# A change to a kernel

A Trainium2 kernel in Tile for eight cores. Each change is traced through the code before it is run; then its result is given, and at the end why.

## The inputs

From the reference program:

~~~python
kernel_name = 'mk_decoder_preln_d1_seqx_r4_4f6002'
~~~

The reference program's inputs, by name, type and shape, before any split over the cores:

~~~text
x: bfloat16 [4, 512, 256]
ctx_1024: bfloat16 [4, 64, 256]
L0_attn_Wq: bfloat16 [256, 256]
L0_attn_bq: bfloat16 [256]
L0_attn_Wk: bfloat16 [256, 256]
L0_attn_bk: bfloat16 [256]
L0_attn_Wv: bfloat16 [256, 256]
L0_attn_bv: bfloat16 [256]
L0_attn_Wo: bfloat16 [256, 256]
L0_attn_bo: bfloat16 [256]
L0_xattn_Wq: bfloat16 [256, 256]
L0_xattn_bq: bfloat16 [256]
L0_xattn_Wk: bfloat16 [256, 256]
L0_xattn_bk: bfloat16 [256]
L0_xattn_Wv: bfloat16 [256, 256]
L0_xattn_bv: bfloat16 [256]
L0_xattn_Wo: bfloat16 [256, 256]
L0_xattn_bo: bfloat16 [256]
L0_ffn_gate_w: bfloat16 [256, 32]
L0_ffn_shared_gate_w: bfloat16 [256, 512]
L0_ffn_shared_up_w: bfloat16 [256, 512]
L0_ffn_shared_down_w: bfloat16 [512, 256]
L0_ffn_routed_gate_w: bfloat16 [32, 256, 512]
L0_ffn_routed_up_w: bfloat16 [32, 256, 512]
L0_ffn_routed_down_w: bfloat16 [32, 512, 256]
~~~

## The kernel

This version passes the check below.

~~~python
import numpy as np
from concourse import bass, mybir
from concourse.kernels.custom_comms.mesh import tile_mesh_allgather_device
bf = mybir.dt.bfloat16
f16 = mybir.dt.float16
f32 = mybir.dt.float32
i32 = mybir.dt.int32
u32 = mybir.dt.uint32
ALU = mybir.AluOpType
ACT = mybir.ActivationFunctionType
AX = mybir.AxisListType
GROUPS = [list(range(8))]
BIG = 20000.0
CAP = 128
def input_shard_spec():
    return {
        "x": (("core_a", "core_b"), None, None),
        "ctx_1024": (("core_a", "core_b"), None, None),
    }
def _tables():
    p = np.arange(128)
    h = np.zeros((128, 348), np.float16)
    e = np.arange(32)
    h[:, 316:348] = 1024 * (e % 4) + 128 * (e // 4)
    h[:, 0:128] = np.eye(128)
    h[:, 128:160] = np.arange(32)
    h[:, 160:168] = np.arange(8)[None, :] * 128 + p[:, None]
    h[112:, 185] = BIG
    h[:, 188:316] = np.arange(1, 129)
    koh = np.zeros((16, 512), np.float16)
    blkind = np.zeros((128, 4, 128), np.float16)
    for kt in range(4):
        row = 8 * (kt // 2) + p // 16
        koh[row, kt * 128 + p] = 1
        blkind[p, kt, row] = 1
    koh[0] = 1
    q = np.arange(256)
    blkq = 8 * (q // 128) + (q % 128) // 16
    pen = (-BIG * (np.arange(16)[:, None] > blkq[None, :])).astype(np.float16)
    g = np.zeros((128, 128 + 512 + 256 + 8), np.float16)
    g[:, 0:128] = p[:, None] < p[None, :]
    g[:, 128:640] = blkind.reshape(128, 512)
    g[:16, 640:896] = pen < 0
    g[:, 896:904] = p[:, None] // 16 == np.arange(8)[None, :]
    core = np.zeros((8, 128, 9), np.float32)
    core[:, :, 0:8] = np.arange(8)[None, :] <= np.arange(8)[:, None, None]
    core[:, :, 8] = 4.0 * np.arange(8)[:, None]
    sel = np.zeros((16, 8, 128), np.float16)
    for i in range(16):
        sel[i, i // 2, 64 * (i % 2):64 * (i % 2) + 64] = 1
    return {"sel": sel, "first": h, "second": g, "koh": koh, "pen": pen, "core": core}
def kernel(tc, ins, outs):
    nc = tc.nc
    V, S, G, PE, SP = nc.vector, nc.scalar, nc.gpsimd, nc.tensor, nc.sync
    out = outs[0]
    T = {k: nc.inline_tensor(v, name="tb_" + k) for k, v in _tables().items()}
    with (
        tc.sbuf_pool(name="cst", bufs=1) as cp,
        tc.sbuf_pool(name="wk", bufs=2) as wk,
        tc.psum_pool(name="ps", bufs=3) as pp,
    ):
        def bank(tag, dt=f32):
            bufs = {"a": 2, "b": 2, "c": 2, "o0": 1, "o1": 1}[tag]
            n = 512 if dt == f32 else 1024
            return pp.tile([128, n], dt, name="bk" + tag, tag=tag, bufs=bufs)
        def load(name, shape, dt, src, eng=None):
            tl = cp.tile(shape, dt, name=name)
            (eng or SP).dma_start(out=tl[:], in_=src)
            return tl
        S.preload_act_table_set("exp_and_others")
        warm = cp.tile([128, 512], f16, name="warm")
        V.memset(warm[:], 0.0)
        wps = bank("b")
        for i in range(9):
            PE.matmul(wps[:], lhsT=warm[:, 0:128], rhs=warm[:], start=True, stop=True)
        X = cp.tile([128, 2, 2, 256], bf, name="X")
        xv = ins["x"][0].rearrange("(t p two) d -> p t two d", t=2, two=2)
        W = {}
        def load_w(a, m, eng):
            W[a, m] = load(f"w_{a}{m}", [128, 2, 256], bf, ins[f"L0_{a}_{m}"].rearrange("(c p) i -> p c i", p=128), eng)
        SP.dma_start(out=X[:, 0], in_=xv[:, 0])
        first = load("first", [128, 348], f16, T["first"][:], S)
        base32 = first[:, 316:348]
        SP.dma_start(out=X[:, 1], in_=xv[:, 1])
        load_w("attn", "Wk", S)
        load_w("attn", "Wq", SP)
        load_w("attn", "Wv", S)
        ident16 = first[:, 0:128]
        iota32 = first[:, 128:160]
        tokid = first[:, 160:168]
        negz = first[:, 184:186]
        iota128 = first[:, 188:316]
        ident32 = cp.tile([128, 128], f32, name="ident32")
        V.tensor_copy(ident32[:], ident16)
        identb = cp.tile([128, 128], bf, name="identb")
        G.tensor_copy(identb[:], ident16)
        bcol = {}
        for a in ("attn", "xattn"):
            for m in ("bk", "bq", "bv"):
                tb = cp.tile([128, 2], bf, name=f"bb_{a}{m}")
                G.dma_start(out=tb[:], in_=ins[f"L0_{a}_{m}"].rearrange("(c p) -> p c", p=128))
                tl = cp.tile([128, 2], f32, name=f"b_{a}{m}")
                G.tensor_scalar_mul(tl[:], tb[:], 0.25 if m == "bq" else 1.0)
                bcol[a, m] = tl
        brow = {}
        for a in ("attn", "xattn"):
            tl = cp.tile([128, 256], bf, name=f"bo_{a}")
            G.dma_start(out=tl[:], in_=ins[f"L0_{a}_bo"][:].partition_broadcast(128))
            brow[a] = tl
        Qp = cp.tile([128, 2, 8, 256], f16, name="Qp")
        Kst = cp.tile([128, 8, 512], f16, name="Kst")
        V.memset(Qp[64:128, 0], 0.0)
        G.memset(Qp[0:64, 1], 0.0)
        for e in range(2):
            SP.dma_start(out=Qp[64 * e:64 * e + 16, e], in_=T["pen"][:].unsqueeze(1).broadcast_to((16, 8, 256)))
            SP.dma_start(out=Kst[64 * e:64 * e + 16], in_=T["koh"][:].unsqueeze(1).broadcast_to((16, 8, 512)))
        sel = cp.tile([128, 8, 128], f16, name="sel")
        G.memset(sel[:], 0.0)
        SP.dma_start(out=sel[0:16], in_=T["sel"][:])
        nmt = cp.tile([128, 2, 128], f16, name="nmt")
        G.memset(nmt[:], 0.0)
        NM = cp.tile([128, 2, 8, 128], f16, name="NM")
        G.memset(NM[:], 0.0)
        negz32 = cp.tile([128, 2], f32, name="negz32")
        G.tensor_copy(negz32[:], negz)
        def stats(src):
            n = len(src)
            st = wk.tile([128, n, 6], f32, name=f"st{n}", bufs=4)
            mv = wk.tile([128, n, 2], f32, name=f"mv{n}", bufs=4)
            for t in range(n):
                V.bn_stats(st[:, t, :], src[t])
                V.bn_aggr(mv[:, t, :], st[:, t, :])
            yield mv
            ve = wk.tile([128, n], f32, name=f"ve{n}", bufs=4)
            V.tensor_scalar(ve[:], mv[:, :, 1], 1e-5, 256.0, ALU.add, ALU.mult)
            y = wk.tile([128, n], f32, name=f"ry{n}", bufs=4)
            V.tensor_scalar(y[:].bitcast(i32), ve[:].bitcast(i32), -0.5, 1597463007.0, ALU.mult, ALU.add)
            a = wk.tile([128, n], f32, name=f"ra{n}", bufs=4)
            for c in (3.0, 12.0):
                if n == 1:
                    V.scalar_tensor_tensor(a[:], y[:], ve[:], y[:], ALU.mult, ALU.mult)
                else:
                    V.tensor_tensor(a[:], y[:], ve[:], ALU.mult)
                    V.tensor_tensor(a[:], a[:], y[:], ALU.mult)
                V.scalar_tensor_tensor(y[:], a[:], -c, y[:], ALU.add, ALU.mult)
            return mv, y
        def layernorm(src, h):
            mv, r = yield from stats(src)
            for t in range(len(src)):
                V.tensor_scalar(h[:, t, :], src[t], mv[:, t, 0:1], r[:, t:t + 1], ALU.subtract, ALU.mult)
            return mv, r
        def weight_t(a, m, scale=1.0):
            wt = cp.tile([128, 2, 256], bf, name=f"wt_{a}{m}")
            ps = bank("b", bf)
            for ic in range(2):
                for oc in range(2):
                    PE.transpose(ps[:, ic * 256 + oc * 128: ic * 256 + oc * 128 + 128], W[a, m][:, oc, ic * 128:(ic + 1) * 128], identb[:])
            S.activation(wt[:].rearrange("p c o -> p (c o)"), ps[:, 0:512], ACT.Copy, scale=scale)
            return wt
        WkT = weight_t("attn", "Wk")
        WqT = weight_t("attn", "Wq", 0.25)
        WvT = weight_t("attn", "Wv")
        hT = [cp.tile([128, 2, 2, 2, 128], f16, name=f"h1T{z}") for z in range(2)]
        for t in range(2):
            h1 = wk.tile([128, 2, 256], f32, name="h1")
            for _ in layernorm([X[:, t, 0], X[:, t, 1]], h1):
                pass
            ps = bank("a")
            for ic in range(2):
                for two in range(2):
                    PE.transpose(ps[:, (2 * ic + two) * 128:(2 * ic + two + 1) * 128], h1[:, two, ic * 128:(ic + 1) * 128], ident32[:])
            p4 = ps[:].rearrange("p (c w q) -> p c (w q)", c=2, w=2)
            S.activation(hT[0][:, :, t].rearrange("p c w q -> p c (w q)"), p4, ACT.Copy)
            V.tensor_tensor(hT[1][:, :, t].rearrange("p c w q -> p c (w q)"), p4, hT[0][:, :, t].rearrange("p c w q -> p c (w q)"), ALU.subtract)
        par = PE.partition_id() % 2
        kd = nc.dram_tensor("kd", [2, 128, 3, 512], f16)
        qd = nc.dram_tensor("qd", [2, 128, 3, 256], f16)
        khl = cp.tile([128, 2, 3, 512], f16, name="khl")
        qhl = cp.tile([128, 2, 3, 256], f16, name="qhl")
        for oc in range(2):
            psk = bank("b")
            for t in range(2):
                n = 0
                for ic in range(2):
                    for hl in range(2):
                        PE.matmul(psk[:, t * 256:(t + 1) * 256], lhsT=WkT[:, ic, oc * 128:(oc + 1) * 128], rhs=hT[hl][:, ic, t].rearrange("p w q -> p (w q)"), start=n == 0, stop=n == 3)
                        n += 1
            psq = bank("a")
            n = 0
            for ic in range(2):
                for hl in range(2):
                    PE.matmul(psq[:, 0:256], lhsT=WqT[:, ic, oc * 128:(oc + 1) * 128], rhs=hT[hl][:, ic, :, bass.ds(par, 1), :].rearrange("p t o q -> p t (o q)"), start=n == 0, stop=n == 3)
                    n += 1
            S.activation(khl[:, oc, 0], psk[:], ACT.Identity, bias=bcol["attn", "bk"][:, oc:oc + 1])
            S.activation(qhl[:, oc, 1], psq[:, 0:256], ACT.Identity, bias=bcol["attn", "bq"][:, oc:oc + 1])
            V.scalar_tensor_tensor(khl[:, oc, 1], psk[:], bcol["attn", "bk"][:, oc:oc + 1], khl[:, oc, 0], ALU.add, ALU.subtract)
            V.tensor_copy(khl[:, oc, 2], khl[:, oc, 0])
            V.scalar_tensor_tensor(qhl[:, oc, 0], psq[:, 0:256], bcol["attn", "bq"][:, oc:oc + 1], qhl[:, oc, 1], ALU.add, ALU.subtract)
            V.tensor_copy(qhl[:, oc, 2], qhl[:, oc, 1])
            SP.dma_start(out=kd[oc], in_=khl[:, oc])
            SP.dma_start(out=qd[oc], in_=qhl[:, oc])
        for oc in range(2):
            for e in range(2):
                SP.dma_start(out=Kst[64 * e + 16:64 * e + 64, 4 * oc:4 * oc + 4], in_=kd[oc].rearrange("(i e d) r f -> e (d r) i f", e=2, d=16)[e])
            for e in range(2):
                SP.dma_start(out=Qp[64 * e + 16:64 * e + 64, e, 4 * oc:4 * oc + 4], in_=qd[oc].rearrange("(i e d) r f -> e (d r) i f", e=2, d=16)[e])
        pid = SP.partition_id()
        Xo = cp.tile([128, 2, 1, 256], bf, name="Xo")
        SP.dma_start(out=Xo[:], in_=xv[:, :, bass.ds(pid % 2, 1), :])
        second = load("second", [128, 904], f16, T["second"][:])
        tri16 = second[:, 0:128]
        blkind = second[:, 128:640].rearrange("p (k b) -> p k b", k=4)
        cmask = second[:, 640:896]
        hmask = second[:, 896:904]
        load_w("attn", "Wo", SP)
        load_w("xattn", "Wk", SP)
        load_w("xattn", "Wv", SP)
        ctxs = load("ctxs", [64, 256], bf, ins["ctx_1024"][0])
        load_w("xattn", "Wq", SP)
        load_w("xattn", "Wo", SP)
        gatew = load("gatew", [128, 2, 32], bf, ins["L0_ffn_gate_w"].rearrange("(c p) e -> p c e", p=128))
        core = load("core", [128, 9], f32, T["core"][bass.ds(pid, 1)].rearrange("o p t -> (o p) t"))
        rle = core[:, 0:8]
        c4 = core[:, 8:9]
        sg = load("sg", [128, 2, 512], bf, ins["L0_ffn_shared_gate_w"].rearrange("(c p) e -> p c e", p=128))
        su = load("su", [128, 2, 512], bf, ins["L0_ffn_shared_up_w"].rearrange("(c p) e -> p c e", p=128))
        sd = load("sd", [128, 4, 256], bf, ins["L0_ffn_shared_down_w"].rearrange("(c p) e -> p c e", p=128))
        rg = load("rg", [128, 4, 2, 512], bf, ins["L0_ffn_routed_gate_w"][bass.ds(pid * 4, 4)].rearrange("e (c p) i -> p e c i", p=128))
        ru = load("ru", [128, 4, 2, 512], bf, ins["L0_ffn_routed_up_w"][bass.ds(pid * 4, 4)].rearrange("e (c p) i -> p e c i", p=128))
        rd = load("rd", [128, 4, 4, 256], bf, ins["L0_ffn_routed_down_w"][bass.ds(pid * 4, 4)].rearrange("e (c p) i -> p e c i", p=128))
        Va = cp.tile([128, 4, 16, 17], f16, name="Va")
        G.memset(Va[:, :, :, 16:17], 1.0)
        for t in range(2):
            psv = bank("a")
            for two in range(2):
                n = 0
                for ic in range(2):
                    for hl in range(2):
                        PE.matmul(psv[:, two * 256:(two + 1) * 256], lhsT=hT[hl][:, ic, t, two, :], rhs=WvT[:, ic, :], start=n == 0, stop=n == 3)
                        n += 1
            V.tensor_copy(Va[:, 2 * t:2 * t + 2, :, 0:16], psv[:].rearrange("p (t h d) -> p t h d", t=2, h=16))
        psb = bank("a")
        for kt in range(4):
            PE.matmul(psb[:, 0:272], lhsT=blkind[:, kt, :], rhs=Va[:, kt].rearrange("p h d -> p (h d)"), start=kt == 0, stop=kt == 3)
        Vb = cp.tile([128, 272], f16, name="Vb")
        S.activation(Vb[:], psb[:, 0:272], ACT.Copy)
        SV = cp.tile([128, 2, 272], f32, name="SV")
        for t in range(2):
            pss = bank("a")
            PE.matmul(pss[:, 0:272], lhsT=cmask[:, t * 128:(t + 1) * 128], rhs=Vb[:], start=True, stop=True)
            S.activation(SV[:, t, :], pss[:, 0:272], ACT.Copy)
        def out_const(a, wt):
            bvb = cp.tile([128, 2, 128], bf, name="bvb" + a)
            for ic in range(2):
                G.tensor_scalar(bvb[:, ic, :], ones16[:], bcol[a, "bv"][:, ic:ic + 1], None, ALU.mult)
            ps = bank("c")
            for ic in range(2):
                PE.matmul(ps[:, 0:256], lhsT=bvb[:, ic, :], rhs=wt[:, ic, :], start=ic == 0, stop=ic == 1)
            r = cp.tile([128, 256], f32, name="oc" + a)
            V.tensor_tensor(r[:], ps[:, 0:256], brow[a][:], ALU.add)
            return r
        ones16 = cp.tile([128, 128], f16, name="ones16")
        G.memset(ones16[:], 1.0)
        WoT = weight_t("attn", "Wo")
        XkT = weight_t("xattn", "Wk")
        XvT = weight_t("xattn", "Wv")
        XqT = weight_t("xattn", "Wq", 0.25)
        XoT = weight_t("xattn", "Wo")
        oc1 = out_const("attn", WoT)
        oc2 = out_const("xattn", XoT)
        xb = cp.tile([128, 2, 256], f32, name="xb")
        for t in range(2):
            G.tensor_tensor(xb[:, t], Xo[:, t, 0], oc1[:], ALU.add)
        cT = cp.tile([128, 2, 2, 64], bf, name="cT")
        psc = bank("b", bf)
        for ic in range(2):
            PE.transpose(psc[:, ic * 64:ic * 64 + 64], ctxs[:, ic * 128:(ic + 1) * 128], identb[0:64, 0:64])
        for r in range(2):
            V.tensor_copy(cT[:, :, r, :], psc[:, 0:128].rearrange("p (c k) -> p c k", c=2))
        psk = bank("b")
        for oc in range(2):
            for ic in range(2):
                PE.matmul(psk[:, oc * 64:oc * 64 + 64], lhsT=XkT[:, ic, oc * 128:(oc + 1) * 128], rhs=cT[:, ic, 0, :], start=ic == 0, stop=ic == 1)
        k2s = cp.tile([128, 2, 2, 64], f16, name="k2s")
        K2 = cp.tile([128, 2, 2, 8, 64], f16, name="K2")
        for oc in range(2):
            S.activation(k2s[:, 0, oc], psk[:, oc * 64:oc * 64 + 64], ACT.Identity, bias=bcol["xattn", "bk"][:, oc:oc + 1])
            V.scalar_tensor_tensor(k2s[:, 1, oc], psk[:, oc * 64:oc * 64 + 64], bcol["xattn", "bk"][:, oc:oc + 1], k2s[:, 0, oc], ALU.add, ALU.subtract)
            for hl in range(2):
                G.tensor_tensor(K2[:, hl, oc], k2s[:, hl, oc].unsqueeze(1).broadcast_to((128, 8, 64)), hmask.unsqueeze(2).broadcast_to((128, 8, 64)), ALU.mult)
        V2 = cp.tile([128, 8, 2, 17], f16, name="V2")
        G.memset(V2[:], 0.0)
        G.memset(V2[0:64, :, 0, 16:17], 1.0)
        G.memset(V2[64:128, :, 1, 16:17], 1.0)
        psv = bank("b")
        for ic in range(2):
            PE.matmul(psv[:, 0:256], lhsT=cT[:, ic].rearrange("p r k -> p (r k)"), rhs=XvT[:, ic, :], start=ic == 0, stop=ic == 1)
        pv4 = psv[:, 0:256].rearrange("p (j e d) -> p j e d", j=8, e=2)
        for e in range(2):
            V.tensor_copy(V2[64 * e:64 * e + 64, :, e, 0:16], pv4[64 * e:64 * e + 64, :, e, :])
        x1 = cp.tile([128, 2, 256], f32, name="x1")
        x1b = cp.tile([128, 2, 256], f32, name="x1b")
        x2 = cp.tile([128, 2, 256], f32, name="x2")
        x3 = cp.tile([128, 2, 256], f32, name="x3")
        h3 = cp.tile([128, 2, 256], f32, name="h3")
        h3T = cp.tile([128, 2, 2, 128], f16, name="h3T")
        eix = cp.tile([128, 2, 8], u32, name="eix")
        meta = cp.tile([128, 2, 8], u32, name="meta")
        yall = cp.tile([128, 2, 8, 256], bf, name="yall")
        agx = [nc.dram_tensor(f"agx{t}", [1024, 256], bf) for t in range(2)]
        ret = [nc.dram_tensor(f"ret{t}", [4, 8, 128, 256], bf) for t in range(2)]
        xs = [cp.tile([128, 256], bf, name=f"xs{t}") for t in range(2)]
        gsum = cp.tile([128, 32], f32, name="gsum")
        psg = bank("c")
        for ic in range(2):
            PE.matmul(psg[:, 0:32], lhsT=ones16[:], rhs=gatew[:, ic, :], start=ic == 0, stop=ic == 1)
        V.tensor_scalar(gsum[:], psg[:, 0:32], -1.0, None, ALU.mult)
        O = [bank("o0"), bank("o1")]
        def max_units():
            late = None
            for t in range(2):
                q = slice(128 * t, 128 * t + 128)
                for g in range(4):
                    mx = wk.tile([128, 2, 2], f32, name="mx", bufs=3)
                    for u in range(2 + 2 * t):
                        if t == 0:
                            j = 2 * g + u
                            s0 = bank("a")
                            for e in range(2):
                                PE.matmul(s0[:, e * 256:(e + 1) * 256], lhsT=Qp[:, e, j, q], rhs=Kst[:, j, 0:256], start=True, stop=True)
                            V.reduce_max(mx[:, u, :], s0[:].rearrange("p (e k) -> p e k", e=2), axis=AX.X)
                        else:
                            j, e = 2 * g + u // 2, u % 2
                            s1 = bank("a")
                            PE.matmul(s1[:], lhsT=Qp[:, e, j, q], rhs=Kst[:, j, :], start=True, stop=True)
                            V.reduce_max(mx[:, u // 2, e:e + 1], s1[:], axis=AX.X)
                        if late:
                            late()
                            late = None
                        yield
                    V.tensor_scalar(NM[:, t, 2 * g:2 * g + 2, 0:128:64], mx[:], -1.0, negz32[:, t:t + 1], ALU.mult, ALU.min)
                    def late(t=t, g=g, q=q):
                        ps = bank("c" if t == 0 else "b", f16)
                        for i in range(2):
                            PE.transpose(ps[:, i * 128:(i + 1) * 128], NM[:, t, 2 * g + i, :], ident16)
                        for e in range(2):
                            S.activation(Qp[64 * e:64 * e + 1, e, 2 * g:2 * g + 2, q], ps[64 * e:64 * e + 1, 0:256].rearrange("p (j q) -> p j q", j=2), ACT.Copy)
            late()
            yield
        def attention_units():
            pv = None
            for t in range(2):
                q = slice(128 * t, 128 * t + 128)
                for j in range(8):
                    for e in ((None,), (0, 1))[t]:
                        b = bank("b")
                        if t == 0:
                            b4 = b[:].rearrange("p (k e q) -> p k e q", k=2, e=2)
                            for n in range(4):
                                PE.matmul(b4[:, n % 2, n // 2], lhsT=Kst[:, j, (n % 2) * 128:(n % 2) * 128 + 128], rhs=Qp[:, n // 2, j, q], start=n == 0, stop=n == 3)
                        else:
                            for kt in range(4):
                                PE.matmul(b[:, kt * 128:(kt + 1) * 128], lhsT=Kst[:, j, kt * 128:(kt + 1) * 128], rhs=Qp[:, e, j, q], start=kt == 0, stop=kt == 3)
                        pT = wk.tile([128, 512], f16, name="pT", bufs=3)
                        S.activation(pT[:], b[:], ACT.Exp)
                        if pv:
                            pv()
                        def pv(t=t, j=j, e=e, pT=pT):
                            for ee in (0, 1) if t == 0 else (e,):
                                h = 2 * j + ee
                                nk = 2 + 2 * t
                                for kt in range(nk):
                                    c = kt * 256 + ee * 128 if t == 0 else kt * 128
                                    PE.matmul(O[t][:, h * 17:h * 17 + 17], lhsT=pT[:, c:c + 128], rhs=Va[:, kt, h, :], start=kt == 0, stop=kt == nk - 1)
                        yield
            pv()
            yield
        ex = [None, None]
        def masked_part(t):
            E = cp.tile([128, 16], f32, name=f"E{t}")
            S.activation(E[:].rearrange("p (j e) -> p j e", e=2), NM[:, t, :, 0:128:64], ACT.Exp)
            ex[t] = cp.tile([128, 16, 17], f32, name=f"ex{t}")
            G.tensor_tensor(ex[t][:], SV[:, t].rearrange("p (h d) -> p h d", h=16), E[:].unsqueeze(2).broadcast_to((128, 16, 17)), ALU.mult)
        def split(t, src, tag, box):
            hi = wk.tile([128, 2, 128], f16, name=f"hi{t}")
            lo = wk.tile([128, 2, 128], f16, name=f"lo{t}")
            ps = bank(tag)
            for ic in range(2):
                PE.transpose(ps[:, ic * 128:(ic + 1) * 128], src[:, ic * 128:(ic + 1) * 128], ident32[:])
            p3 = ps[:, 0:256].rearrange("p (c q) -> p c q", c=2)
            yield
            S.activation(hi[:], p3, ACT.Copy)
            yield
            V.tensor_tensor(lo[:], p3, hi[:], ALU.subtract)
            box[:] = [hi, lo]
        def times(ps, z, wt):
            n = 0
            for x in z:
                for ic in range(2):
                    PE.matmul(ps, lhsT=x[:, ic], rhs=wt[:, ic, :], start=n == 0, stop=n == 3)
                    n += 1
        def chain(t):
            A, Bk = ("c", "c") if t == 0 else ("a", "b")
            z = []
            tot = wk.tile([128, 16, 17], f32, name=f"tot{t}")
            V.tensor_tensor(tot[:], O[t][:, 0:272].rearrange("p (h d) -> p h d", h=16), ex[t][:], ALU.add)
            rc = wk.tile([128, 16], f32, name=f"rc{t}")
            V.reciprocal(rc[:], tot[:, :, 16])
            cx = wk.tile([128, 256], f32, name=f"cx{t}")
            V.tensor_tensor(cx[:].rearrange("p (h d) -> p h d", h=16), tot[:, :, 0:16], rc[:].unsqueeze(2).broadcast_to((128, 16, 16)), ALU.mult)
            yield
            yield from split(t, cx, A, z)
            yield
            ps = bank(Bk)
            times(ps[:, 0:256], z, WoT)
            yield
            V.tensor_tensor(x1[:, t], ps[:, 0:256], xb[:, t], ALU.add)
            h2 = wk.tile([128, 1, 256], f32, name=f"h2{t}")
            yield from layernorm([x1[:, t]], h2)
            yield
            yield from split(t, h2[:, 0], A, z)
            G.tensor_tensor(x1b[:, t], x1[:, t], oc2[:], ALU.add)
            yield
            q2 = wk.tile([128, 2, 2, 128], f16, name=f"q2{t}")
            psq = bank(Bk)
            for oc in range(2):
                n = 0
                for x in z:
                    for ic in range(2):
                        PE.matmul(psq[:, oc * 128:(oc + 1) * 128], lhsT=XqT[:, ic, oc * 128:(oc + 1) * 128], rhs=x[:, ic], start=n == 0, stop=n == 3)
                        n += 1
            yield
            bq = bcol["xattn", "bq"]
            for oc in range(2):
                S.activation(q2[:, 0, oc], psq[:, oc * 128:(oc + 1) * 128], ACT.Identity, bias=bq[:, oc:oc + 1])
            yield
            mx = wk.tile([128, 16], f32, name=f"mx2{t}")
            ss = []
            for oc in range(2):
                ss.append(bank(A))
                PE.matmul(ss[oc][:], lhsT=q2[:, 0, oc], rhs=K2[:, 0, oc].rearrange("p h k -> p (h k)"), start=True, stop=True)
                V.scalar_tensor_tensor(q2[:, 1, oc], psq[:, oc * 128:(oc + 1) * 128], bq[:, oc:oc + 1], q2[:, 0, oc], ALU.add, ALU.subtract)
            yield
            V.reduce_max(mx[:, 0:8], ss[0][:].rearrange("p (h k) -> p h k", h=8), axis=AX.X)
            yield
            V.reduce_max(mx[:, 8:16], ss[1][:].rearrange("p (h k) -> p h k", h=8), axis=AX.X)
            def scores(oc, b):
                for j in range(4):
                    n = j
                    for a, c in ((0, 0), (0, 1), (1, 0)):
                        PE.matmul(b[:, j * 128:(j + 1) * 128], lhsT=K2[:, a, oc, 2 * j:2 * j + 2, :].rearrange("p h k -> p (h k)"), rhs=q2[:, c, oc], start=n == 0, stop=False)
                        n += 1
            def shift(oc, b):
                for j in range(4):
                    PE.matmul(b[:, j * 128:(j + 1) * 128], lhsT=sel[:, oc * 4 + j, :], rhs=nmt[:, t], start=False, stop=j == 3)
                p2 = wk.tile([128, 512], f16, name=f"p2{t}")
                S.activation(p2[:], b[:], ACT.Exp)
                return p2
            def pv2(oc, p2):
                for j in range(4):
                    jj = oc * 4 + j
                    PE.matmul(O2[:, jj * 34:jj * 34 + 34], lhsT=p2[:, j * 128:(j + 1) * 128], rhs=V2[:, jj].rearrange("p e d -> p (e d)"), start=True, stop=True)
            b0 = bank(Bk)
            scores(0, b0)
            nm2 = wk.tile([128, 16], f16, name=f"nm2{t}")
            V.tensor_scalar(nm2[:], mx[:], -1.0, None, ALU.mult)
            yield
            pn = bank(A, f16)
            PE.transpose(pn[0:16, 0:128], nm2[:], ident16)
            V.tensor_copy(nmt[0:16, t, :], pn[0:16, 0:128])
            yield
            O2 = bank(f"o{t}")
            b1 = bank(A)
            scores(1, b1)
            p20 = shift(0, b0)
            yield
            p21 = shift(1, b1)
            yield
            pv2(0, p20)
            yield
            pv2(1, p21)
            yield
            tot2 = O2[:, 0:272].rearrange("p (h d) -> p h d", h=16)
            V.reciprocal(rc[:], tot2[:, :, 16])
            V.tensor_tensor(cx[:].rearrange("p (h d) -> p h d", h=16), tot2[:, :, 0:16], rc[:].unsqueeze(2).broadcast_to((128, 16, 16)), ALU.mult)
            yield
            yield from split(t, cx, A, z)
            yield
            ps = bank(Bk)
            times(ps[:, 0:256], z, XoT)
            yield
            V.tensor_tensor(x2[:, t], ps[:, 0:256], x1b[:, t], ALU.add)
            yield ROUTER
            yield from split(t, x2[:, t], A, z)
            st = stats([x2[:, t]])
            mv = next(st)
            yield
            psl = bank(Bk)
            times(psl[:, 0:32], z, gatew)
            lc = wk.tile([128, 32], f32, name=f"lc{t}")
            V.scalar_tensor_tensor(lc[:], gsum[:], mv[:, 0, 0:1], psl[:, 0:32], ALU.mult, ALU.add)
            top = wk.tile([128, 8], f32, name=f"top{t}")
            V.max(top[:], lc[:])
            V.max_index(eix[:, t], top[:], lc[:])
            tile_mesh_allgather_device(tc, meta[:, t], eix[:, t, 0:1], "R p t -> S p (R t)", replica_groups=GROUPS, stream=f"m{t}")
            yield
            try:
                while True:
                    next(st)
            except StopIteration as end:
                r = end.value[1]
            sc = wk.tile([128, 1], f32, name=f"sc{t}")
            V.tensor_scalar(sc[:], top[:, 0:1], r[:], 0.5, ALU.mult, ALU.mult)
            S.activation(sc[:], sc[:], ACT.Tanh)
            V.tensor_scalar(h3[:, t], x2[:, t], mv[:, 0, 0:1], r[:], ALU.subtract, ALU.mult)
            V.tensor_scalar(sc[:], sc[:], 0.5, 0.5, ALU.mult, ALU.add)
            V.tensor_scalar(xs[t][:], h3[:, t], sc[:], None, ALU.mult)
            tile_mesh_allgather_device(tc, agx[t][:].rearrange("(r p) d -> p r d", p=128), xs[t][:], "R p d -> S p R d", replica_groups=GROUPS, stream=f"x{t}")
            yield
        def swiglu(t, xT, wg, wu, wd, box):
            pg, pu = bank("b"), bank("c")
            for ps, w in ((pg, wg), (pu, wu)):
                for I in range(4):
                    for ic in range(2):
                        PE.matmul(ps[:, I * 128:(I + 1) * 128], lhsT=w[:, ic, I * 128:(I + 1) * 128], rhs=xT[:, ic], start=ic == 0, stop=ic == 1)
                if ps is pg:
                    th = wk.tile([128, 512], f32, name="th", bufs=3)
                    S.activation(th[:], pg[:], ACT.Tanh, scale=0.5)
            yield
            V.scalar_tensor_tensor(th[:], th[:], 1.0, pg[:], ALU.add, ALU.mult)
            act = wk.tile([128, 512], bf, name="act", bufs=3)
            V.tensor_tensor(act[:], th[:], pu[:], ALU.mult)
            yield
            ps = bank("o1")
            for I in range(4):
                PE.matmul(ps[:, 0:256], lhsT=act[:, I * 128:(I + 1) * 128], rhs=wd[:, I, :], start=I == 0, stop=I == 3)
            box[:] = [ps]
        def shared(t):
            ps = bank("o0")
            for ic in range(2):
                PE.transpose(ps[:, ic * 128:(ic + 1) * 128], h3[:, t, ic * 128:(ic + 1) * 128], ident32[:])
            S.activation(h3T[:, t], ps[:, 0:256].rearrange("p (c q) -> p c q", c=2), ACT.Copy)
            yield
            box = []
            yield from swiglu(t, h3T[:, t], sg, su, sd, box)
            V.scalar_tensor_tensor(x3[:, t], box[0][:, 0:256], 0.5, x2[:, t], ALU.mult, ALU.add)
            yield
        lst = [cp.tile([128, 4], i32, name=f"lst{t}") for t in range(2)]
        ri = [cp.tile([128, 1], i32, name=f"ri{t}") for t in range(2)]
        def lists(t):
            eloc = wk.tile([128, 8], f32, name="eloc")
            V.tensor_scalar(eloc[:], meta[:, t], c4, None, ALU.subtract)
            oh = wk.tile([128, 4, 8], f16, name="oh")
            V.tensor_tensor(oh[:], eloc[:].unsqueeze(1).broadcast_to((128, 4, 8)), iota32[:, 0:4].unsqueeze(2).broadcast_to((128, 4, 8)), ALU.is_equal)
            yield
            cnt = wk.tile([128, 4], f16, name="cnt")
            with nc.allow_low_precision("counts up to 8"):
                V.reduce_sum(cnt[:], oh[:], axis=AX.X)
            pb = bank(("o0", "a")[t])
            PE.matmul(pb[:, 0:4], lhsT=tri16, rhs=cnt[:], start=True, stop=True)
            inc = wk.tile([128, 4, 8], f32, name="inc")
            for e in range(4):
                V.tensor_tensor_scan(inc[:, e], ones16[:, 0:8], oh[:, e], 0.0, ALU.mult, ALU.add)
            A = wk.tile([128, 8, 4], f16, name="A")
            V.tensor_tensor(A[:], oh[:].rearrange("p e c -> p c e"), tokid.unsqueeze(2).broadcast_to((128, 8, 4)), ALU.mult)
            yield
            V.tensor_tensor(inc[:], inc[:], pb[:, 0:4].unsqueeze(2).broadcast_to((128, 4, 8)), ALU.add)
            V.tensor_tensor(inc[:], inc[:], oh[:], ALU.mult)
            pos = wk.tile([128, 8], f32, name="pos")
            V.reduce_sum(pos[:], inc[:].rearrange("p e c -> p c e"), axis=AX.X)
            yield
            B = wk.tile([128, 8, 128], f16, name="B")
            pl = bank(("o0", "a")[t])
            for c in range(8):
                V.tensor_scalar(B[:, c, :], iota128, pos[:, c:c + 1], None, ALU.is_equal)
                PE.matmul(pl[:, 0:4], lhsT=B[:, c, :], rhs=A[:, c, :], start=c == 0, stop=c == 7)
                if c % 2 == 1:
                    yield
            V.tensor_copy(lst[t][:], pl[:, 0:4])
            yield
        def gathers(t):
            xg = []
            for e in range(4):
                g = wk.tile([128, 256], bf, name="xg", bufs=8)
                G.indirect_dma_start(out=g[:], out_offset=None, in_=agx[t][:], in_offset=bass.IndirectOffsetOnAxis(ap=lst[t][:, e:e + 1].bitcast(u32), axis=0))
                xg.append(g)
            return xg
        def expert(t, e, xg):
            px = bank("o0", bf)
            for ic in range(2):
                PE.transpose(px[:, ic * 128:(ic + 1) * 128], xg[:, ic * 128:(ic + 1) * 128], identb[:])
            xT = wk.tile([128, 2, 128], bf, name="xT", bufs=3)
            S.activation(xT[:].rearrange("p c q -> p (c q)"), px[:, 0:256], ACT.Copy)
            yield
            box = []
            yield from swiglu(t, xT, rg[:, e], ru[:, e], rd[:, e], box)
            ye = wk.tile([128, 256], bf, name="ye", bufs=4)
            S.activation(ye[:], box[0][:, 0:256], ACT.Copy, scale=0.5)
            tile_mesh_allgather_device(tc, ret[t][e].rearrange("r p d -> p r d"), ye[:], "R p d -> S p R d", replica_groups=GROUPS, stream=f"r{t}{e}")
            yield
        def pipeline(gens):
            gens, live = list(gens), []
            while gens or live:
                if gens:
                    live.insert(0, gens.pop(0))
                live = [g for g in live if next(g, g) is not g]
                yield
        big = cp.tile([128, 2], f32, name="big")
        ok = cp.tile([128, 2], f32, name="ok")
        late = cp.tile([128, 2, 32], f32, name="late")
        def rows(t):
            own = wk.tile([128, 1], f32, name="own")
            V.tensor_copy(own[:], eix[:, t, 0:1])
            m = wk.tile([128, 8], f32, name="mb")
            V.tensor_copy(m[:], meta[:, t])
            oh = wk.tile([128, 32, 8], f16, name="oh32")
            V.tensor_tensor(oh[:], m[:].unsqueeze(1).broadcast_to((128, 32, 8)), iota32.unsqueeze(2).broadcast_to((128, 32, 8)), ALU.is_equal)
            yield
            cnt = wk.tile([128, 32], f16, name="cnt32")
            with nc.allow_low_precision("counts up to 8"):
                V.reduce_sum(cnt[:], oh[:], axis=AX.X)
            pb = bank("a")
            PE.matmul(pb[:, 0:32], lhsT=tri16, rhs=cnt[:], start=True, stop=False)
            PE.matmul(pb[:, 32:64], lhsT=ones16[:], rhs=cnt[:], start=False, stop=True)
            base = wk.tile([128, 32], f32, name="base")
            V.scalar_tensor_tensor(base[:], iota32, own[:], base32, ALU.is_equal, ALU.mult)
            row = wk.tile([128, 1], f32, name="row")
            V.reduce_sum(row[:], base[:], axis=AX.X)
            sel32 = wk.tile([128, 40], f32, name="sel32")
            V.scalar_tensor_tensor(sel32[:, 32:40], m[:], own[:], rle, ALU.is_equal, ALU.mult)
            yield
            V.scalar_tensor_tensor(sel32[:, 0:32], iota32, own[:], pb[:, 0:32], ALU.is_equal, ALU.mult)
            V.reduce_max(big[:, t:t + 1], pb[:, 32:64], axis=AX.X)
            pos = wk.tile([128, 1], f32, name="pos1")
            V.reduce_sum(pos[:], sel32[:], axis=AX.X)
            V.tensor_scalar(ok[:, t:t + 1], pos[:], CAP + 0.5, None, ALU.is_lt)
            V.tensor_scalar(pos[:], pos[:], float(CAP), -1.0, ALU.min, ALU.add)
            V.tensor_tensor(ri[t][:], pos[:], row[:], ALU.add)
            nh = wk.tile([128, 1], f32, name="nh")
            V.tensor_scalar(nh[:], ok[:, t:t + 1], -0.5, 0.5, ALU.mult, ALU.add)
            V.tensor_scalar(late[:, t], iota32, own[:], nh[:], ALU.is_equal, ALU.mult)
            yield
        flag = cp.tile([128, 1], i32, name="flag")
        def overflow():
            V.tensor_tensor(flag[:], big[:, 0:1], big[:, 1:2], ALU.max)
            most = nc.values_load(flag[0:1, 0:1], min_val=0, max_val=1024)
            with tc.If(most > CAP):
                xsT = []
                for t in range(2):
                    px = bank("o0", bf)
                    for ic in range(2):
                        PE.transpose(px[:, ic * 128:(ic + 1) * 128], xs[t][:, ic * 128:(ic + 1) * 128], identb[:])
                    xsT.append(wk.tile([128, 2, 128], bf, name="xT", bufs=3))
                    S.activation(xsT[t][:].rearrange("p c q -> p (c q)"), px[:, 0:256], ACT.Copy)
                with tc.For_i(0, 32, 1) as i:
                    w = []
                    for m, c in (("gate", 2), ("up", 2), ("down", 4)):
                        w.append(wk.tile([128, c, 1024 // c], bf, name="ow" + m, bufs=1))
                        SP.dma_start(out=w[-1][:], in_=ins[f"L0_ffn_routed_{m}_w"][bass.ds(i, 1)].rearrange("o (c p) f -> p (o c) f", p=128))
                    for t in range(2):
                        box = []
                        run(swiglu(t, xsT[t], *w, box))
                        V.scalar_tensor_tensor(x3[:, t], box[0][:, 0:256], late[:, t, bass.ds(i, 1)], x3[:, t], ALU.mult, ALU.add)
        def collect(t):
            yg = wk.tile([128, 256], bf, name="yg")
            G.indirect_dma_start(out=yg[:], out_offset=None, in_=ret[t][:].rearrange("e r p d -> (e r p) d"), in_offset=bass.IndirectOffsetOnAxis(ap=ri[t][:].bitcast(u32), axis=0))
            yield
            yo = wk.tile([128, 256], bf, name="yo")
            V.scalar_tensor_tensor(yo[:], yg[:], ok[:, t:t + 1], x3[:, t], ALU.mult, ALU.add)
            tile_mesh_allgather_device(tc, yall[:, t], yo[:], "R p d -> S p R d", replica_groups=GROUPS, stream=f"y{t}")
            for hf in range(2):
                ov = out[2 * hf:2 * hf + 2].rearrange("b (t p two) d -> t p b two d", t=2, two=2)[t]
                (SP, (SP, S)[t])[hf].dma_start(out=ov, in_=yall[:, t, 4 * hf:4 * hf + 4].rearrange("p (b two) d -> p b two d", two=2))
            yield
        def run(gen, n=10 ** 6):
            for _ in range(n):
                if next(gen, gen) is gen:
                    return False
            return True
        def weave(a, b):
            while run(a, 1):
                run(b, 1)
        ROUTER = "router"
        shared_early = 5
        EN = mybir.EngineType
        mu, au, ch0, ch1 = max_units(), attention_units(), chain(0), chain(1)
        run(mu, 5)
        for i in range(8):
            run(au, 1)
            run(mu, 1)
            if i == 4:
                masked_part(0)
        run(au, 1)
        run(ch0)
        run(mu, 1)
        for i in range(15):
            run(au, 1)
            run(mu, 1)
        masked_part(1)
        run(mu)
        run(au)
        run(ch1, 7)
        with tc.manual_schedule(engines={EN.PE, EN.DVE, EN.Activation, EN.Pool}):
            xg = [[], []]
            def batch0():
                yield from lists(0)
                xg[0] = gathers(0)
                yield
            def expert_at(t, e):
                yield from expert(t, e, xg[t][e])
            p = pipeline([shared(0)] + [expert_at(0, e) for e in range(4)] + [shared(1)] + [expert_at(1, e) for e in range(4)])
            b0 = batch0()
            run(ch1, 2)
            while next(ch1) is not ROUTER:
                if not run(b0, 1) and shared_early:
                    run(p, 1)
                    shared_early -= 1
            run(ch1)
            run(p, 0)
            run(lists(1))
            xg[1] = gathers(1)
            run(p, 2)
            run(rows(0))
            run(p, 4)
            run(rows(1))
            run(p)
            overflow()
            run(collect(0))
            run(collect(1))
~~~

## The check

Each version is built for the chip and then run in the instruction-level simulator with its race detector on. The run must end, and the outputs must be finite and agree with the reference within bounds. A version can fail by a data race, a semaphore race, a deadlock, NaN or inf, wrong values, a read of memory that it has not written, or a refusal by the build. The simulator fills memory that was never written with NaN and refuses most reads of bytes that still belong to an earlier tile. Tile gives a tile its slot at its first write; tiles of one tag take their slots in the order in which the code first writes them, while other ready work may be reordered; a deadlock over slots is found when the kernel is built.

## Change 1, to the kernel above

~~~diff
--- before.py
+++ after.py
@@ -316,6 +316,7 @@
             PE.matmul(psg[:, 0:32], lhsT=ones16[:], rhs=gatew[:, ic, :], start=ic == 0, stop=ic == 1)
         V.tensor_scalar(gsum[:], psg[:, 0:32], -1.0, None, ALU.mult)
         O = [bank("o0"), bank("o1")]
+        SUB, ROUND, ROUTER = "sub", "round", "router"
         def max_units():
             late = None
             for t in range(2):
@@ -526,8 +527,10 @@
                 if ps is pg:
                     th = wk.tile([128, 512], f32, name="th", bufs=3)
                     S.activation(th[:], pg[:], ACT.Tanh, scale=0.5)
+                    yield SUB
             yield
             V.scalar_tensor_tensor(th[:], th[:], 1.0, pg[:], ALU.add, ALU.mult)
+            yield SUB
             act = wk.tile([128, 512], bf, name="act", bufs=3)
             V.tensor_tensor(act[:], th[:], pu[:], ALU.mult)
             yield
@@ -603,8 +606,16 @@
             while gens or live:
                 if gens:
                     live.insert(0, gens.pop(0))
-                live = [g for g in live if next(g, g) is not g]
-                yield
+                for g in list(live) if banks_free else live[::-1]:
+                    while (got := next(g, g)) is SUB:
+                        yield SUB
+                    if got is g:
+                        live.remove(g)
+                    yield SUB
+                yield ROUND
+        def rounds(p, n):
+            while n and (got := next(p, p)) is not p:
+                n -= got is ROUND
         big = cp.tile([128, 2], f32, name="big")
         ok = cp.tile([128, 2], f32, name="ok")
         late = cp.tile([128, 2, 32], f32, name="late")
@@ -680,8 +691,6 @@
         def weave(a, b):
             while run(a, 1):
                 run(b, 1)
-        ROUTER = "router"
-        shared_early = 5
         EN = mybir.EngineType
         mu, au, ch0, ch1 = max_units(), attention_units(), chain(0), chain(1)
         run(mu, 5)
@@ -691,39 +700,44 @@
             if i == 4:
                 masked_part(0)
         run(au, 1)
-        run(ch0)
         run(mu, 1)
         for i in range(15):
             run(au, 1)
             run(mu, 1)
+            run(ch0, 2)
         masked_part(1)
         run(mu)
         run(au)
         run(ch1, 7)
         with tc.manual_schedule(engines={EN.PE, EN.DVE, EN.Activation, EN.Pool}):
             xg = [[], []]
-            def batch0():
+            def expert_at(t, e):
+                yield from expert(t, e, xg[t][e])
+            p = pipeline([shared(0)] + [expert_at(0, e) for e in range(4)] + [shared(1)] + [expert_at(1, e) for e in range(4)])
+            def first():
+                yield from ch0
                 yield from lists(0)
                 xg[0] = gathers(0)
                 yield
-            def expert_at(t, e):
-                yield from expert(t, e, xg[t][e])
-            p = pipeline([shared(0)] + [expert_at(0, e) for e in range(4)] + [shared(1)] + [expert_at(1, e) for e in range(4)])
-            b0 = batch0()
-            run(ch1, 2)
+            banks_free = False
+            bg = first()
             while next(ch1) is not ROUTER:
-                if not run(b0, 1) and shared_early:
+                if not run(bg, 1):
                     run(p, 1)
-                    shared_early -= 1
+            run(bg)
             run(ch1)
-            run(p, 0)
+            banks_free = True
+            rounds(p, 0)
             run(lists(1))
             xg[1] = gathers(1)
-            run(p, 2)
+            rounds(p, 3)
             run(rows(0))
-            run(p, 4)
+            rounds(p, 4)
             run(rows(1))
             run(p)
             overflow()
-            run(collect(0))
-            run(collect(1))
+            c0, c1 = collect(0), collect(1)
+            run(c0, 1)
+            run(c1, 1)
+            run(c0)
+            run(c1)
~~~

### Trace

1. Hunks in order.
 - `SUB, ROUND, ROUTER` become names beside `O`; the later `ROUTER` and `shared_early` go.
 - `swiglu` gains `yield SUB` after the gate half (tags `b`, `th`) and after the first `V.scalar_tensor_tensor`.
 - `pipeline` yields per generator, oldest first while `banks_free` is false; `rounds` counts `ROUND`.
 - `run(ch0)` is split: two steps per trip of the 15-trip loop (tags `c`, `o0`), the remainder inside `manual_schedule` through `first()`.
 - The early loop runs `p` without a cap (tags `o0`, `b`, `c`), and `run(p, 2)` becomes `rounds(p, 3)`.
 - The two `collect` generators issue both gathers first (tags `yg`, `yo`).

2. Names. `swiglu`, `pipeline` and `rounds` read closure variables. `SUB` and `ROUND` are bound before any generator that reads them starts. `banks_free = False` precedes the first `run(p, 1)`, and a generator body starts only at `next`. `def first()` rebinds the name of the table tile `first`, but `ident16`, `tokid`, `iota128`, `base32` and the rest were sliced earlier and no later line uses the old name. `b0` in the chain is a local there. Closed.

3. Chain yields, counted: 1 cx; 2-4 split; 5 times; 6-7 layernorm; 8-10 split and x1b; 11 psq; 12 q2; 13 ss; 14-15 maxima, b0; 16 pn; 17 shift 0; 18 shift 1; 19-20 pv2; 21 cx; 22-24 split; 25 times; 26 ROUTER; 27-29 split and stats; 30 meta; 31 xs allgather. The loop gives ch0 exactly 15 × 2 = 30, so the meta allgather is traced before the manual block and the `xs` one inside it.

4. Is `O[0]` complete when ch0 reads it? Attention yields 8 times for t=0, and the ninth step calls the held `pv` of j=7. The preceding loop runs eight and `run(au, 1)` the ninth, so every matmul into `O[0]` is traced before `V.tensor_tensor(tot...` . `ex[0]` comes from `masked_part(0)` at i == 4. By then max units have advanced 5+5 = 10, past the eight t=0 units and past the `NM` write of g=3. Closed by that order.

5. Do ch0's banks collide with the interleaved attention? Attention takes `b` and `O[1]` on `o1`; max units for t=1 take `a`, and `b` in `late`. The last `c` bank of `late` for t=0 is taken at max step 9, before ch0. So ch0 has both `c` slots alone. Inside it, `psq`, `ss[0]`, `ss[1]` want three slots, but the last read of `psq` is the oc=1 `scalar_tensor_tensor`, which needs only `q2[:, 0, 1]` and not `ss[1]`. These are yields 11-13, outside `manual_schedule`, so that ready read can free the slot. `b0`, `pn`, `b1`: `pn` is freed by the `nmt` copy. `O2` on `o0` waits for the `tot` read of step 1. No cycle.

6. Work tags: `st1`, `mv1`, `ve1`, `ry1`, `ra1` have bufs=4 and are used by two stats calls per chain, four in all, so new interleaving cannot reuse a live one. `hi0`/`hi1` and the rest carry t in their names. Closed.

7. The manual block. ch1 has 7 steps done. Loop bodies follow yields 8 to 25, hence 18 bodies. `bg`: body 1 gives ch0's yield 31; body 2 ends ch0 and reaches the first yield of `lists(0)`; bodies 2-9 are its 8 yields; body 10 does `gathers(0)`; body 11 finds it exhausted. Thus `p` gets bodies 11-18, eight steps, after ch1's yields 18 to 25.

8. The eight steps of `p`:
 - 1: shared(0) transposes into `o0` and writes `h3T`.
 - 2: ROUND.
 - 3: shared's `pg` in `b`, `th`.
 - 4: `pu` in `c`.
 - 5: expert 0 transposes into `o0`, `xT`.
 - 6: ROUND.
 - 7: shared's `th*pg`, last read of `pg`.
 - 8: `act`, last read of `pu`.
 
 `xg[0]` was set in body 10, before step 5 indexes it; `h3[:, 0]` was written in body 1.

9. Could fixed engine order deadlock on slots here? On `o1`, ch1's `O2` is first written at yield 19 and read at 21. The first `swiglu` bank on `o1` comes only after shared's step 8, in a later round, so it cannot fall between `pv2(0)` and `pv2(1)`. On `b`, ch1's `b0` is last read at 17; `pg` lives over bodies 13 to 17; ch1's next `b` is at 25 with two slots. On `c`, ch0 is finished and only `pu` is held. On `o0`, `pb`, `pl`, shared's transpose and `px` each have their reader traced before the next first write. No cycle.

10. Do in-order waits on other cores close a cycle? `lists(0)` in body 2 makes DVE wait for `meta[:, 0]`, whose send was traced at ch0's yield 30. Pool's gathers in body 10 wait for `agx[0]`, sent in body 1. Every core traces those sends before the corresponding waits, and no ch1 result feeds them. The helper's body is not printed; its calls keep their own streams `m0`, `x0`, `m1`, `x1`.

11. After ROUTER, `run(ch1)` finishes with `psl` on `b`, where no `pg` is live. `rounds(p, 0)` does nothing. `lists(1)` uses `a`. Then `rounds(p, 3)` resumes round 3, whose list was already fixed oldest first: expert 0 `pg`/`pu`, expert 1 `px`. Round 4, newest first: expert 2 `px`; expert 1 `pg`/`pu` (second slot of `b` and `c`); expert 0 `th`, `act`; shared down into `o1`, read into `x3`. Round 5: expert 3 `px`; expert 2 reuses the slots of expert 0, whose readers were traced in round 4; expert 0 takes `o1` after shared's read. Steady state is two slots, and `th`, `act`, `xT` with three hold. Does reordering break at the switch? The switch falls inside round 3 with shared's banks already read, so it does not.

12. Later rounds: shared(1) enters at round 6 and batch-1 experts at round 7, after `xg[1]`. Finished generators are removed from `live` while a copy is iterated. `run(p)` drains everything. `overflow` runs `swiglu` to the end, so its extra yields emit no instruction and the order is unchanged.

13. `collect`: both `yg` gathers precede both `yo`; bufs=2 covers two live tiles. `ri[t]`, `ok` and `x3` are complete before, and `ret[1]` sends are traced in `run(p)` before the second gather. Values are unaffected.

14. Weighing: every instruction keeps its operands; only the interleaving moves. The riskiest new access is shared(0)'s `pg`/`pu` and `px` beside a live ch1, closed by `pg` being read in body 17 before ch1's next `b`, and by the first `swiglu` `o1` bank lying after `O2` is read. The residual risk is in the unprinted helper. The forecast is a pass.

Verdict before the run: it passes the check (chance of passing: 83 in 100).

### Result

The version passed the check.

## Why change 1 passed

A near version deadlocked:

~~~text
concourse.bass_interp.DeadlockException: Deadlock detected!
Tile bkb_1322 (needed by I-1323, InstMatmult from kernel.py::401) is waiting for a slot of tag 'b' of pool 'ps' (bufs=2); all of that tag's slots are held by bkb_1261, bkb_1298.
If the tiles on a line above must be live at the same time, raise bufs= for their tag or give some of them another tag.
Core 0, ins I-1324, InstMatmult from kernel.py::401 deadlocked waiting for instruction I-1323, InstMatmult from kernel.py::401 to start in instruction I-1324
Core 0, ins I-1325, InstMatmult from kernel.py::401 deadlocked waiting for instruction I-1324, InstMatmult from kernel.py::401 to start in instruction I-1325
[cut]
~~~

From that version to this one:

~~~diff
--- before.py
+++ after.py
@@ -607,5 +607,5 @@
                 if gens:
                     live.insert(0, gens.pop(0))
-                for g in list(live):
+                for g in list(live) if banks_free else live[::-1]:
                     while (got := next(g, g)) is SUB:
                         yield SUB
@@ -720,4 +720,5 @@
                 xg[0] = gathers(0)
                 yield
+            banks_free = False
             bg = first()
             while next(ch1) is not ROUTER:
@@ -726,4 +727,5 @@
             run(bg)
             run(ch1)
+            banks_free = True
             rounds(p, 0)
             run(lists(1))
~~~

The easiest place to break is tag `b`, which has two slots, while ch1 still has to run `times(psl[:, 0:32], z, gatew)` inside `manual_schedule`. `live.insert(0, ...)` puts the newest generator first. With `banks_free` false, `live[::-1]` steps the oldest first. The eight early steps of `p` therefore end on shared(0)'s `th*pg` and `act`. No `pg` still awaits a read when ch1 takes `psl`.

The near version used `list(live)`. Its eight steps are shared's transposes, ROUND, expert 0's `px`, shared's `pg`, shared's `pu`, ROUND, expert 1's `px`, expert 0's `pg`. Two `pg` banks, already read by their `Tanh`, then still await their last read. PE's next `b` tile is ch1's `psl`, while DVE has ch1's `lc`, which reads `psl`, ahead of shared's `th*pg`, which would free a slot.

The message says I-1323 needs `bkb_1322` while `bkb_1261` and `bkb_1298` hold both slots. By the traced order those two are shared's and expert 0's `pg`, the only `b` tiles whose last read is still to come. Its line is the matmul in `times`, and the traced order makes it the call on `psl`.

The deciding rule comes from the message and the code: a first write waits for a slot, and fixed engine order keeps the freeing read behind it. `banks_free = True` comes only after `run(ch1)`.

On a chip. No chip run of this version is shown, and a pass in the simulator leaves that open.

The trace in hindsight. The forecast was right, and for the real reason. Steps 7, 8 and 11 decided it: 18 bodies, eight of them for `p`, ending at shared's `act`, so that `psl` meets "no `pg` is live". A recount gives the same numbers: ch1's yields 8 to 25, `bg` exhausted at body 11, `pg` written in body 13 and last read in body 17. Step 10 rested on the unprinted allgather helper; the result settles that doubt for the simulator.

To carry over. When generators sharing two-slot PSUM tags are advanced partway under a fixed engine order, list which banks still await a read at the stopping point, and check that, where they hold all of a tag's slots, the next tile of that tag does not stand ahead of their readers.
